# Two-batch AdaLN transformer block: modulated attention and a gated block-scaled MLP

A Trainium2 kernel in raw Bass, and a series of changes to it. Each change is traced through the code, then its result is given.

For each of two batches the kernel walks 256 head and key-tile pairs: PE writes scores in half units into three rotating PSUM slots, the vector engine takes row maxima, and the scalar engine writes exponentials into the eight-slot ring `e_v`. Seven tiles later PE accumulates each pair of tiles into the two banks of `acc` in four `attend` steps; the two row tiles swap banks between steps 1 and 2, with a wait on `half_attended` between them. When a head ends, the vector engine copies `acc[:, 0:512]` and the scalar engine copies `acc[:, 512:1024]` into `ost`, gpsimd splits the result in `split_head`, and DMAs store it. The same `acc` banks serve as `quarter[2]` and `quarter[3]` during preparation and as projection and MLP space at the end. Everything is ordered by counting semaphores, where `past(k)` names the count after increment number k + 1.

## The inputs

The reference program's inputs, by name, type and shape:

~~~text
L0_attn_x: float32 [2, 2048, 256]
L0_attn_query_proj: float32 [16, 16, 256]
L0_attn_key_proj: float32 [16, 16, 256]
L0_attn_value_proj: float32 [16, 64, 256]
L0_attn_output_proj: float32 [256, 16, 64]
L0_ffn_w_gate: float32 [704, 256]
L0_ffn_w_up: float32 [704, 256]
L0_ffn_w_down: float32 [256, 704]
L0_c: float32 [2, 256]
L0_wmod: float32 [256, 1536]
~~~

## The kernel

This version passes the check below. Parts that the changes do not touch are left out, as marked.

~~~python
import concourse.bass as bass
from concourse import mybir
from contextlib import ExitStack
F32 = mybir.dt.float32
F16 = mybir.dt.float16
BF16 = mybir.dt.bfloat16
I32 = mybir.dt.int32
F32R = mybir.dt.float32r
ALU = mybir.AluOpType
ACT = mybir.ActivationFunctionType
AX = mybir.AxisListType
B, N, D, H, VD, F = 2, 2048, 256, 16, 64, 704
HV = H * VD
P = 128
NT = N // P
EPS = 1e-5
BELOW_ONE = 1.0 - 2.0 ** -24
SNAP = 1.5 * 2.0 ** 22
EXPONENT = 0x7F800000
SQUARE = (2.0 ** 23 / 12.0) ** 0.5
FLOOR = 5461.0 * 1024.0
LEAST = 1e-30
GROUP = 4
NG = NT // GROUP
JT = H * NT
JG = JT // GROUP
UNITS = 2 * JT
LAG = 7
ERING = 8
EARLY = 9
FCH = 6
TILES = B * NT
QUADS = TILES // GROUP
V_AT, E_AT = 98272, 163808
WV_AT, WO_AT, OST_AT, VP_AT, WGU_AT, WQ_AT, WK_AT = 90080, 81888, 73696, 67552, 56288, 54240, 52192
HI_AT, ST_AT = 48096, 35808
class Tally:
    def __init__(self, sem, step=1):
        self.sem, self.step = sem, step
    def past(self, k):
        return self.sem, self.step * (k + 1)
class Own:
    def __init__(self, sem):
        self.sem, self.n = sem, 0
    def next(self):
        self.n += 1
        return self.sem, self.n
# ... lines 48 to 64 left out
def adaln_block(nc, x, cT, wmod, wq, wk, wv, wo, wgu, wd, out):
    ctx = ExitStack()
    with ctx:
        def sb(name, shape, dt=F32):
            return ctx.enter_context(nc.sbuf_tensor(name, shape, dt))
        def place(name, shape, at, dt=F32):
            return nc.alloc_sbuf_tensor_at(name, shape, dt, offset=at)
        def tally(name, step=1):
            return Tally(ctx.enter_context(nc.semaphore(name)), step)
        def own(name):
            return Own(ctx.enter_context(nc.semaphore(name)))
        pe, act, dve, pool, sp = nc.tensor, nc.scalar, nc.vector, nc.gpsimd, nc.sync
        qk_d = nc.dram_tensor("qk_parts", [B, 2, 2, 256, N], F16).ap()
        o_d = nc.dram_tensor("o_heads", [B, 2, HV, N], F32).ap()
        rows_d = nc.dram_tensor("mod_rows", [4, B, D], F32).ap()
# ... lines 80 to 126 left out
        slot = [ctx.enter_context(nc.psum_tensor(f"slot{i}", [P, 1024], F32)) for i in range(3)]
        acc = ctx.enter_context(nc.psum_tensor("acc", [P, 1024], F32))
        quarter = [slot[2][:, 0:512], slot[2][:, 512:1024], acc[:, 0:512], acc[:, 512:1024]]
        def region(tensor, at, *shape):
            size = 1
            for s in shape:
# ... lines 133 to 139 left out
        def blocks(ap):
            return ap.rearrange("p (a b) -> p a b", b=16)
        def wide(ap, nb):
            return ap.unsqueeze(2).to_broadcast([P, nb, 16])
# ... lines 144 to 194 left out
        def down_at(i):
            return acc[:, 512:512 + D] if i + 1 < TILES else acc[:, 0:D]
        def mix_range(i):
            return 0 if 0 <= i - 3 < TILES else F, F + D if 0 <= i - 1 < TILES else F
# ... lines 199 to 215 left out
        c_exp, wqk_high, wv_high, tok_out = tally("c_exp"), tally("wqk_high"), tally("wv_high"), tally("tok_out")
        part_high, v_act, gu_turned = tally("part_high"), tally("v_act"), tally("gu_turned")
        dn_turned, exped, cor_made, took_high = tally("dn_turned"), tally("exped"), tally("cor_made"), tally("took_high")
        wgu_high, wdb_high, xq_high, hq_high = tally("wgu_high"), tally("wdb_high"), tally("xq_high"), tally("hq_high")
        silu_made, mix_squared, zx_made = tally("silu_made"), tally("mix_squared"), tally("zx_made")
        c_silu, mod_cols, xn_made, var_made = tally("c_silu"), tally("mod_cols"), tally("xn_made"), tally("var_made")
        part_low, wqk_low, tok_low, v_dve = tally("part_low"), tally("wqk_low"), tally("tok_low"), tally("v_dve")
        most_made, ratio_made, even_made = tally("most_made"), tally("ratio_made"), tally("even_made")
        lines_made = tally("lines_made")
        rows_read, rows_made, gu_quant, dn_quant = tally("rows_read"), tally("rows_made"), tally("gu_quant"), tally("dn_quant")
        maxed, took_low = tally("maxed"), tally("took_low")
        wgu_low, wdb_low, x2_made, moments = tally("wgu_low"), tally("wdb_low"), tally("x2_made"), tally("moments")
        var2_made, hid_mul, out_made = tally("var2_made"), tally("hid_mul"), tally("out_made")
        mix_normal, mix_added, mix_snapped = tally("mix_normal"), tally("mix_added"), tally("mix_snapped")
        xq_low, hq_low = tally("xq_low"), tally("hq_low")
        dve_own = own("dve_own")
        mod_mm, rows_mm, tok_turned, qk_mm = tally("mod_mm"), tally("rows_mm"), tally("tok_turned"), tally("qk_mm")
        v_mm, gu_turn, dn_turn, scored = tally("v_mm"), tally("gu_turn"), tally("dn_turn"), tally("scored")
        half_attended = tally("half_attended")
        attended, bound_mm, proj_mm, x_turned = tally("attended"), tally("bound_mm"), tally("proj_mm"), tally("x_turned")
        gate_mm, up_mm, h_turned, down_mm = tally("gate_mm"), tally("up_mm"), tally("h_turned"), tally("down_mm")
        rstd2_made = tally("rstd2_made")
        uses, last_uses = bank_uses()
        def values_copied(b, i, c):
            if i < EARLY:
                return v_act.past(b * (NT + EARLY) + 2 * i + c)
            return v_dve.past(b * (NT - EARLY) + i - EARLY) if c else v_act.past(b * (NT + EARLY) + EARLY + i)
        def quarter_read(use):
            kind, n = use
            if kind == "qk":
                return part_low.past(n)
            if kind == "v":
                tile, c = divmod(n, 2)
                return values_copied(*divmod(tile, NT), c)
            if kind == "rows":
                return rows_read.past(n)
            if kind == "gu":
                return gu_turned.past(n)
            return dn_turned.past((0, 2, 3, 5)[n])
        def quarter_of(b, kind, n):
            return quarter[uses[b][kind, n][0]]
        def normalised(b, g):
            return xn_made.past(b * NG + g)
        def load_x(b, g):
            sp.dma_start(x_v[:, g * GROUP:(g + 1) * GROUP, :],
                         x_t[b][:, g * GROUP:(g + 1) * GROUP, :]).then_inc(got_x[g].sem, 16)
        def load_qk_weights():
            sp.dma_start(wq_s[:, :, :], wq.rearrange("(k p) n -> p k n", p=P)).then_inc(got_qkw.sem, 16)
            sp.dma_start(wk_s[:, :, :], wk.rearrange("(k p) n -> p k n", p=P)).then_inc(got_qkw.sem, 16)
        def load_stack(b, h):
            s = h % 2
            if h >= 2:
                sp.wait_ge(*scored.past(b * UNITS + 2 * ((h - 2) * NT + NT - 1) + 1))
            rows = slice(h * 16, h * 16 + 16)
            q, k = qk_d[b, 0, :, rows, :], qk_d[b, 1, :, rows, :]
            odd = q.rearrange("a r (f c n) -> c a r f n", c=2, n=512)
            for c in range(2):
                for t in range(2):
                    at = c * 64 + t * 32
                    sp.dma_start(stq[at:at + 32, s, :].rearrange("p (f n) -> p f n", n=512),
                                 odd[c]).then_inc(stack_in[s].sem, 16)
                    sp.dma_start(stk[at:at + 32, s, :], k[t:t + 1].to_broadcast([2, 16, N])).then_inc(stack_in[s].sem, 16)
        def store_head(b, h):
            sp.wait_ge(*head_split.past(4 * (b * H + h) + 3))
            for part, src in enumerate((ost_hi[:, :].bitcast(F32), ost[:, :])):
                for half in range(2):
                    sp.dma_start(o_d[b, part, h * VD:(h + 1) * VD, half * 1024:(half + 1) * 1024],
                                 src[half * VD:(half + 1) * VD, :]).then_inc(o_out.sem, 16)
        def load_heads(u):
            b, r = divmod(u, NT // 2)
            if u >= 2:
                sp.wait_ge(*proj_mm.past(2 * u - 3))
            sp.wait_ge(*o_out.past(b * H + H - 1))
            for part in range(2):
                sp.dma_start(o_r[:, u % 2, part].bitcast(F32),
                             o_d[b, part, :, r * 256:(r + 1) * 256].rearrange("(c p) n -> p c n", p=P)).then_inc(o_in[u % 2].sem, 16)
        def load_tokens(q):
            b, r = divmod(q, NG)
            if q >= 2:
                sp.wait_ge(*x2_made.past(GROUP * q - GROUP - 1))
            sp.dma_start(xi_r[q % 2], x_t[b][:, r * GROUP:(r + 1) * GROUP, :]).then_inc(x_in[q % 2].sem, 16)
        def sync_program():
# ... lines 298 to 305 left out
            for b in range(B):
                if b:
                    sp.wait_ge(*attended.past(b * JT - 1))
                    for i in range(2):
                        sp.dma_start(wd_r[i], wd[i * P:(i + 1) * P, :]).then_inc(got_wd.sem, 16)
# ... lines 311 to 329 left out
                for j in range(JT + LAG):
# ... lines 331 to 337 left out
                    if j == JT - 8 and b + 1 < B:
                        sp.wait_ge(*vp_made.past(b * JG + JG - 4))
                        for g in range(NG):
                            load_x(b + 1, g)
                    if j in (JT - 8, JT - 4) and b == B - 1:
                        q = (j - JT + 8) // 4
                        sp.wait_ge(*vp_made.past(b * JG + JG - 4 + q))
                        load_heads(q)
                    if j == JT and b == B - 1:
                        sp.wait_ge(*vp_made.past(b * JG + JG - 2))
                        for q in range(2):
                            load_tokens(q)
# ... lines 350 to 366 left out
        def products(o, pairs):
            for n, (xl, xh, wl, wh) in enumerate(pairs):
                for m, (a, w) in enumerate(((xh, wh), (xh, wl), (xl, wh))):
                    mm = pe.matmul(o, a, w, start=(n == 0 and m == 0), stop=(n == len(pairs) - 1 and m == 2))
            return mm
        def idle_turns(o, n):
            for _ in range(n):
                pe.transpose(o[:, 0:P], ident[:, :], ident[:, :])
        def turn_tokens(b, g):
# ... lines 376 to 379 left out
            elif b:
                pe.wait_ge(*exped.past(b * UNITS - 1))
            elif g == 1:
                pe.wait_ge(*ratio_made.past(0))
            if b == 0 and g == 0:
                pe.wait_ge(*made_ident.past(1))
            for k in range(2):
                for i in range(GROUP):
                    mm = pe.transpose(z[:, k * 512 + i * P:k * 512 + (i + 1) * P],
                                      xn_r[:, g, i, k * P:(k + 1) * P], ident[:, :])
            mm.then_inc(tok_turned.sem)
        def take_quarter(b, kind, n):
            q, before = uses[b][kind, n]
            if before:
                pe.wait_ge(*quarter_read(before))
            elif b == 0 and q < 2:
                pe.wait_ge(*mod_cols.past(0))
            elif b and q < 2:
                pe.wait_ge(*exped.past(b * UNITS - 1))
            elif b:
                pe.wait_ge(*(took_low if q == 2 else took_high).past(b * H - 1))
            return quarter[q]
        def bounds():
            pe.wait_ge(*wsq_made.past(0))
            pe.wait_ge(*most_made.past(0))
            for o in range(2):
                for r in range(2):
                    at = 4 * o + 2 * r
                    for k in range(2):
                        mm = pe.matmul(slot[1][:, at:at + 2], wsq[o][:, k, r * P:(r + 1) * P], most[:, 0, k, :],
                                       start=(k == 0), stop=(k == 1))
            mm.then_inc(bound_mm.sem)
        def queries_keys(b, g, r):
            w_lo, w_hi = (wq_lo, wq_hi) if r < 2 else (wk_lo, wk_hi)
            rows = r % 2
            o = take_quarter(b, "qk", (b * NG + g) * 4 + r)
            products(o, [(w_lo[:, k, rows * P:(rows + 1) * P], w_hi[:, k, rows * P:(rows + 1) * P],
                          hT_lo[g][:, k, :], hT_hi[g][:, k, :]) for k in range(2)]).then_inc(qk_mm.sem)
        def values(b, i, c):
            g, m = divmod(i, GROUP)
            o = take_quarter(b, "v", 2 * (b * NT + i) + c)
            products(o, [(hT_lo[g][:, k, m * P:(m + 1) * P], hT_hi[g][:, k, m * P:(m + 1) * P],
                          wv_lo[:, k, c * 512:(c + 1) * 512], wv_hi[:, k, c * 512:(c + 1) * 512])
                         for k in range(2)]).then_inc(v_mm.sem)
        def mod_rows_pe():
            pe.wait_ge(*got_mod2.past(0))
            pe.wait_ge(*lines_made.past(0))
            o = take_quarter(0, "rows", 0)
            for k in range(2):
                for t, v in enumerate(row_order):
                    mm = pe.matmul(o[32 * t:32 * t + 32, 0:D], lines[:, k].rearrange("p a b -> p (a b)"),
                                   wm[:, k, 512 + v * D:512 + (v + 1) * D], start=(k == 0), stop=(k == 1))
            mm.then_inc(rows_mm.sem)
        def turn_gate_up():
            pe.wait_ge(*gu_quant.past(1))
            for n in range(6):
                k, lo = n // 3, n % 3 * 4
                o = take_quarter(0, "gu", n)
                for j in range(min(4, 11 - lo)):
                    mm = pe.transpose(o[:, j * P:(j + 1) * P], wgu_r[:, lo + j, k * P:(k + 1) * P], ident[:, :])
                mm.then_inc(gu_turn.sem)
        def turn_down():
            pe.wait_ge(*dn_quant.past(1))
            for n in range(4):
                dt, lo, m = n // 2, (0, 4)[n % 2], (4, 2)[n % 2]
                o = take_quarter(1, "dn", n)
                for j in range(m):
                    w = min(P, F - (lo + j) * P)
                    mm = pe.transpose(o[0:w, j * P:(j + 1) * P],
                                      wd_r[dt][:, (lo + j) * P:(lo + j) * P + w], ident[:, :])
                mm.then_inc(dn_turn.sem)
        def prepare_pe(b):
            if b == 0:
# ... lines 453 to 474 left out
            else:
                turn_gate_up()
        def scores(b, j, half):
            h, i = divmod(j, NT)
            u = 2 * j + half
            s = u % 3
            if half == 0 and i == 0:
                pe.wait_ge(*stack_in[h % 2].past(b * (H // 2) + h // 2))
            if u >= 3:
                pe.wait_ge(*exped.past(b * UNITS + u - 3))
            elif s < 2:
                pe.wait_ge(*tok_out.past(b * NG + 2 + s))
            else:
                for q in range(2):
                    pe.wait_ge(*quarter_read(last_uses[b][q]))
            for c in range(2):
                for side in range(2):
                    mm = pe.matmul(slot[s][side * VD:(side + 1) * VD, c * 512:(c + 1) * 512],
                                   stk[c * 64:c * 64 + 64, h % 2, i * P + side * VD:i * P + (side + 1) * VD],
                                   stq[c * 64:c * 64 + 64, h % 2, half * 512:half * 512 + 512], start=True, stop=True)
            mm.then_inc(scored.sem)
        def attend(b, n):
            pair, step = divmod(n, 4)
            j = 2 * pair + step % 2
            last = step >= 2
            h, i = divmod(j, NT)
            g, gi = divmod(j, GROUP)
            if step == 0 and gi == 0:
                pe.wait_ge(*vp_made.past(b * JG + g))
            if step == 0 and i == 0 and h:
                pe.wait_ge(*took_low.past(b * H + h - 1))
                pe.wait_ge(*took_high.past(b * H + h - 1))
            elif step == 0 and i == 0:
                for q in range(2, 4):
                    pe.wait_ge(*quarter_read(last_uses[b][q]))
            if step == 2:
                pe.wait_ge(*half_attended.past(b * JT // 2 + pair))
            for side in range(2):
                c = (pair + last + side) % 2
                rows = slice(side * 64, side * 64 + 64)
                for half in range(2):
                    n0 = half * 1024 + c * 512
                    mm = pe.matmul(acc[half * VD:(half + 1) * VD, c * 512:(c + 1) * 512], vp[rows, g % 3, gi, half, :],
                                   e_v[rows, j % ERING, n0:n0 + 512], start=(i == 0 and not last),
                                   stop=(i == NT - 1 and last))
            if step == 1:
                mm.then_inc(half_attended.sem)
            if last:
                mm.then_inc(attended.sem)
        def project(i):
            u, r = divmod(i, 2)
            b = i // NT
            if r == 0:
                pe.wait_ge(*o_in[u % 2].past(u // 2))
            if i % NT == 0:
                pe.wait_ge(*wo_split.past(8 * b + 7))
            if i < 3:
                pe.wait_ge(*exped.past(B * UNITS - 1))
            elif i == 3:
                pe.wait_ge(*took_low.past(B * H - 1))
            else:
                pe.wait_ge(*x2_made.past(i - 1))
            products(proj[i], [(o_r[:, u % 2, 1, c, r * P:(r + 1) * P], o_r[:, u % 2, 0, c, r * P:(r + 1) * P],
                                wo_lo[b][:, c, :], wo_hi[b][:, c, :]) for c in range(8)]).then_inc(proj_mm.sem)
        def turn_x(i):
            pe.wait_ge(*in_scaled.past(i))
            if i:
                pe.wait_ge(*xq_low.past(i - 1))
            else:
                pe.wait_ge(*took_high.past(B * H - 1))
            for k in range(2):
                mm = pe.transpose(acc[:, 768 + k * P:768 + (k + 1) * P],
                                  mix_q[:, (i + 1) % 2, F + k * P:F + (k + 1) * P], ident[:, :])
            mm.then_inc(x_turned.sem)
        def down(i):
            b = i // NT
            pe.wait_ge(*hq_low.past(i))
            if i % NT == 0:
# ... lines 553 to 559 left out
        def turn_h(i):
            pe.wait_ge(*hid_scaled.past(i))
            if i:
                pe.wait_ge(*hq_low.past(i - 1))
            else:
                pe.wait_ge(*x2_made.past(2))
            for c in range(FCH):
                mm = pe.transpose(tp[:, c * P:(c + 1) * P], mix_q[:, (i + 3) % 2, c * P:(c + 1) * P], ident[:, :])
            mm.then_inc(h_turned.sem)
        def gate_up(i):
            pe.wait_ge(*xq_low.past(i))
# ... lines 571 to 576 left out
            for w in range(2):
                for c in range(2):
                    n0 = w * F + c * 352
                    mm = products(gu[w][:, c * 512:c * 512 + 352],
                                  [(xqT_lo[:, i % 2, k, :], xqT_hi[:, i % 2, k, :], wgu_lo[:, k, n0:n0 + 352],
                                    wgu_hi[k][:, n0:n0 + 352]) for k in range(2)])
                mm.then_inc((up_mm if w else gate_mm).sem)
        def tensor_program():
            pe.wait_ge(*made_ident.past(1))
            idle_turns(acc, 26)
            pe.wait_ge(*got_mod.past(0))
            pe.wait_ge(*c_silu.past(0))
            for j in range(4):
                for k in range(2):
                    mm = pe.matmul(slot[2][:, 2 * j:2 * j + 2], wm[:, k, j * P:(j + 1) * P], sc4[:, 1, k, :],
                                   start=(k == 0), stop=(k == 1))
            mm.then_inc(mod_mm.sem)
            idle_turns(acc, 6)
            for b in range(B):
                prepare_pe(b)
                for j in range(JT + LAG):
                    if j == JT + 3 and b == B - 1:
                        project(0)
                        project(1)
                    jv = j - LAG
                    begins = jv > 0 and jv % NT == 0
                    for half in range(2):
                        if j < JT:
                            scores(b, j, half)
                        if jv >= 0 and not begins:
                            attend(b, 2 * jv + half)
                    if begins:
                        attend(b, 2 * jv)
                        attend(b, 2 * jv + 1)
                    if j < NT - EARLY:
                        for c in range(2):
                            values(b, EARLY + j, c)
                    if b + 1 < B and j in (JT + 3, JT + 5):
                        turn_tokens(b + 1, (j - JT) // 2 - 1)
            project(2)
            for i in range(2, TILES + 4):
                if i <= TILES + 1:
                    turn_x(i - 2)
                if 4 <= i <= TILES + 2:
                    turn_h(i - 4)
                if i == TILES + 2:
                    pe.wait_ge(*hid_mul.past(TILES - 1))
                    idle_turns(slot[0], 30)
                    turn_h(TILES - 1)
                if i + 1 < TILES:
                    project(i + 1)
                if i <= TILES + 1:
# ... lines 629 to 631 left out
        def high(dst, src):
            return act.copy(dst, src)
        def take_tokens(b, g):
            z = slot[g % 2]
            act.wait_ge(*tok_turned.past(b * NG + g))
            if b == 0 and g == 0:
                act.wait_ge(*mod_cols.past(0))
            if b and g < 2:
                act.wait_ge(*attended.past(b * JT - 6 + g))
            for dst in (hT[g], hT_hi[g]):
                for k in range(2):
                    ins = act.activation(dst[:, k, :], z[:, k * 512:(k + 1) * 512], ACT.Identity,
                                         bias=sa[:, k, b:b + 1], scale=a1[:, k, b:b + 1])
            ins.then_inc(tok_out.sem)
        def part_act(b, g, r):
            n = (b * NG + g) * 4 + r
            act.wait_ge(*qk_mm.past(n))
            if g >= 2 or b:
                act.wait_ge(*part_out[g % 2][r].past((b * NG + g) // 2 - 1))
            if n == 0:
                act.wait_ge(*even_made.past(0))
            act.activation(part_r[g % 2][:, r, 0, :], quarter_of(b, "qk", n), ACT.Copy,
                           scale=even[:, r // 2, r % 2, b:b + 1]).then_inc(part_high.sem)
        def take_values_act(b, i):
            if i == 0:
                act.wait_ge(*normalised(b, NG - 1))
            if b == 0 and i == 4:
                act.wait_ge(*rows_mm.past(0))
            if b == 0 and i == 10:
                act.wait_ge(*rows_made.past(0))
            if b == 0 and i == 12:
                act.wait_ge(*rows_out.past(0))
            for c in range(2 if i < EARLY else 1):
                n = 2 * (b * NT + i) + c
                act.wait_ge(*v_mm.past(n))
                act.copy(v_sb[:, i * HV + c * 512:i * HV + (c + 1) * 512], quarter_of(b, "v", n)).then_inc(v_act.sem)
        def prepare_act(b):
            if b == 0:
# ... lines 670 to 675 left out
            else:
                act.wait_ge(*attended.past(b * JT - 1))
            for g in range(NG):
                for r in range(4):
# ... lines 680 to 689 left out
            if b == 0:
                for n in range(6):
                    k, lo = n // 3, n % 3 * 4
                    m = min(4, 11 - lo)
                    act.wait_ge(*gu_turn.past(n))
                    act.copy(wguT[:, k, lo * P:(lo + m) * P], quarter_of(b, "gu", n)[:, 0:m * P]).then_inc(gu_turned.sem)
            else:
                for n in range(4):
                    dt, lo = n // 2, (0, 4)[n % 2]
                    o = quarter_of(b, "dn", n)
                    act.wait_ge(*dn_turn.past(n))
                    for j, r, c in ((0, P, 4),) if lo == 0 else ((0, P, 1), (1, VD, 1)):
                        act.copy(wdT[0:r, lo + j:lo + j + c, dt * P:(dt + 1) * P],
                                 o[0:r, j * P:(j + c) * P].rearrange("p (a b) -> p a b", b=P)).then_inc(dn_turned.sem)
        def exponent(b, j, half):
            g, i = divmod(j, GROUP)
            u = 2 * j + half
            act.wait_ge(*maxed.past(b * UNITS + u))
            if half == 0 and j >= ERING:
                act.wait_ge(*attended.past(b * JT + j - ERING))
            act.activation(e_v[:, j % ERING, half * 1024:(half + 1) * 1024], slot[u % 3][:, :], ACT.Exp,
                           bias=nm[:, g % 4, i, half:half + 1], accum_out=ssum[:, g % 4, i, half:half + 1]).then_inc(exped.sem)
        def attend_act(b):
            act.wait_ge(*v_mm.past(2 * (b * NT + EARLY) - 1))
            for p in range(2):
                for r in range(4):
                    act.wait_ge(*part_out[p][r].past(b * NG // 2 + 1))
            for j in range(JT + LAG):
                jv = j - LAG
                if j == ERING - 2:
                    act.wait_ge(*v_mm.past(2 * (b * NT + 3 * GROUP) - 1))
                if j == ERING - 1:
                    act.wait_ge(*v_mm.past(2 * (b * NT + NT) - 1))
                if b + 1 < B and j in (JT + 4, JT + 6):
                    take_tokens(b + 1, (j - JT) // 2 - 2)
                for half in range(2):
                    if half == 1 and jv >= 0 and jv % NT == NT - 1:
                        h = jv // NT
                        act.wait_ge(*attended.past(b * JT + jv))
                        if b * H + h >= 1:
                            act.wait_ge(*o_out.past(b * H + h - 1))
                        act.copy(ost[:, 512:1024], acc[:, 512:1024]).then_inc(took_high.sem)
                    if j < JT:
                        exponent(b, j, half)
                    if half == 0 and j < NT - EARLY:
                        take_values_act(b, EARLY + j)
                    if half == 0 and j % GROUP == 0 and GROUP <= j <= JT:
                        g = j // GROUP - 1
                        act.wait_ge(*diff_made.past(b * JG + g))
                        act.activation(cor[:, g % 4], dlt[:, g % 4], ACT.Exp).then_inc(cor_made.sem)
                if j == JT + 2 and b == B - 1:
                    act.wait_ge(*vp_made.past(B * JG - 1))
                    for k in range(2):
                        high(wgu_hi[k][:, :], wguT[:, k, :]).then_inc(wgu_high.sem)
                    stretch(0)
                    square(1)
                    stretch(1)
        def split_down_act(b):
            act.wait_ge(*wd_folded.past(b * FCH + FCH - 1))
            high(wdb_hi[b][:, :, :], wdb[b][:, :, :]).then_inc(wdb_high.sem)
        def square(i):
            lo, hi = mix_range(i)
            act.wait_ge(*mix_normal.past(i - 1))
            act.activation(mix_sq[:, lo:hi], mix_n[:, lo:hi], ACT.Square, scale=SQUARE).then_inc(mix_squared.sem)
        def stretch(i):
            act.wait_ge(*rstd2_made.past(i))
            if i:
                act.wait_ge(*input_made.past(i - 1))
            act.activation(zx, x2_r[:, i % 7, :], ACT.Identity, bias=shift[:, i % 2:i % 2 + 1],
                           scale=rstd[:, i % 2, 0:1]).then_inc(zx_made.sem)
        def take_x(i):
            act.wait_ge(*x_turned.past(i))
            if i >= 2:
                act.wait_ge(*up_mm.past(i - 2))
            high(xqT_hi[:, i % 2].rearrange("p a b -> p (a b)"), acc[:, 768:1024]).then_inc(xq_high.sem)
        def take_h(i):
            act.wait_ge(*h_turned.past(i))
            if i >= 2:
                act.wait_ge(*down_mm.past(i - 2))
            high(hqT_hi[i % 2], tp[:, 0:768].rearrange("p (a b) -> p a b", b=D)).then_inc(hq_high.sem)
        def silu(i):
            act.wait_ge(*gate_mm.past(i))
            if i >= 2:
                act.wait_ge(*hid_mul.past(i - 2))
            act.activation(sg[:, i % 2, :].rearrange("p (a b) -> p a b", b=352),
                           gu[0][:, :].rearrange("p (a b) -> p a b", b=512)[:, :, 0:352], ACT.Silu).then_inc(silu_made.sem)
        def scalar_program():
            act.dma_start(sc4[:, 0], cT).then_inc(got_c.sem, 16)
            act.dma_start(wm[:, :, 0:512], wm_d[:, :, 0:512]).then_inc(got_mod.sem, 16)
            act.wait_ge(*got_c.past(0))
            act.activation(sc4[:, 1], sc4[:, 0], ACT.Exp, scale=-1.0).then_inc(c_exp.sem)
            for b in range(B):
                prepare_act(b)
                attend_act(b)
            act.wait_ge(*attended.past(B * JT - 1))
            for i in range(2, TILES + 4):
                if i <= TILES + 1:
# ... lines 787 to 799 left out
        def low(eng, dst, full, hi):
            return eng.tensor_tensor(dst, full, hi.bitcast(F32), ALU.subtract)
        def settle(ins):
            sem, n = dve_own.next()
            ins.then_inc(sem)
            dve.wait_ge(sem, n)
# ... lines 806 to 814 left out
        def normalise(b, g):
            dve.wait_ge(*rstd_made.past(b * NG + g))
            if b:
                dve.wait_ge(*attended.past(b * JT - 8 + g // 2))
            for i in range(GROUP):
                ins = dve.tensor_scalar(xn_r[:, g, i, :], x_v[:, g * GROUP + i, :], mv[:, g, i, 0:1],
                                        rstd[:, g, i:i + 1], ALU.subtract, ALU.mult)
            ins.then_inc(xn_made.sem)
        def low_tokens(b, g):
            dve.wait_ge(*tok_out.past(b * NG + g))
            low(dve, hT_lo[g][:, :, :], hT[g], hT_hi[g][:, :, :]).then_inc(tok_low.sem)
        def weight_step(b, n):
# ... lines 827 to 833 left out
            if n == 0 and b == 1:
                dve.wait_ge(*got_wd.past(0))
                dve.wait_ge(*o_out.past(H - 1))
            if s == 0:
                ins = dve.tensor_reduce(amax, blocks(src), AX.X, ALU.max, apply_absolute_value=True)
# ... lines 839 to 852 left out
            else:
                dve.tensor_tensor(blocks(src), blocks(xn), wide(scale, nb), ALU.mult).then_inc((dn_quant if b else gu_quant).sem)
                return
            settle(ins)
# ... lines 857 to 878 left out
        def part_dve(b, g, r):
            n = (b * NG + g) * 4 + r
            dve.wait_ge(*part_high.past(n))
            dve.scalar_tensor_tensor(part_r[g % 2][:, r, 1, :], quarter_of(b, "qk", n), even[:, r // 2, r % 2, b:b + 1],
                                     part_r[g % 2][:, r, 0, :], ALU.mult, ALU.subtract).then_inc(part_low.sem)
        def take_values_dve(b, i):
            tile = b * NT + i
            dve.wait_ge(*v_mm.past(2 * tile + 1))
            if b == 0 and i == 12:
                dve.wait_ge(*rows_out.past(0))
            if b == 0 and i == 13:
                dve.wait_ge(*gu_turn.past(5))
            if b and i == 10:
                dve.wait_ge(*dn_turn.past(3))
            dve.tensor_copy(v_sb[:, i * HV + 512:(i + 1) * HV], quarter_of(b, "v", 2 * tile + 1)).then_inc(v_dve.sem)
        def prepare_dve(b):
# ... lines 895 to 905 left out
            for g in range(NG):
                for r in range(4):
# ... lines 908 to 912 left out
                    if b == 0 and g == 0 and r == 3:
                        normalise(0, 3)
                    if b == 0 and g == NG - 1:
                        weight_step(b, step)
                        step += 1
                if g + 2 < NG:
                    low_tokens(b, g + 2)
            for s in range(step, 18):
                if b == 0 and s == 13:
                    mod_rows_dve()
                weight_step(b, s)
        def maximum(b, j, half):
            g, i = divmod(j, GROUP)
            u = 2 * j + half
            dve.wait_ge(*scored.past(b * UNITS + u))
            dve.tensor_reduce(nm[:, g % 4, i, half:half + 1], slot[u % 3][:, :], AX.X, ALU.max, negate=True).then_inc(maxed.sem)
        def attend_dve(b):
            for j in range(JT + LAG):
                jv = j - LAG
                for half in range(2):
                    if j < JT:
                        maximum(b, j, half)
                if jv >= 0 and jv % NT == NT - 1:
                    h = jv // NT
                    dve.wait_ge(*attended.past(b * JT + jv))
                    if b * H + h >= 1:
                        dve.wait_ge(*o_out.past(b * H + h - 1))
                    dve.tensor_copy(ost[:, 0:512], acc[:, 0:512]).then_inc(took_low.sem)
                if j < NT - EARLY:
                    take_values_dve(b, EARLY + j)
                if j == JT + 2 and b + 1 < B:
                    stats(b + 1, 0)
                    stats(b + 1, 1)
                    normalise(b + 1, 0)
                    normalise(b + 1, 1)
                    stats(b + 1, 2)
                    low_tokens(b + 1, 0)
                    stats(b + 1, 3)
                    normalise(b + 1, 2)
                if j == JT + 6 and b + 1 < B:
                    low_tokens(b + 1, 1)
                    normalise(b + 1, 3)
                if j == JT + 2 and b == B - 1:
                    dve.wait_ge(*wgu_high.past(1))
                    dve.wait_ge(*attended.past(B * JT - 5))
                    dve.wait_ge(*got_rows.past(0))
                    for i in range(2):
                        token_moments(i)
                        low(dve, wgu_lo[:, i, :], wguT[:, i, :], wgu_hi[i][:, :]).then_inc(wgu_low.sem)
                    mix_normalise(1)
                    mix_snap(1)
# ... lines 964 to 976 left out
        def hidden_product(i):
            dve.wait_ge(*up_mm.past(i))
            dve.wait_ge(*silu_made.past(i))
            dve.tensor_tensor(mix[:, 0:F].rearrange("p (a b) -> p a b", b=352),
                              sg[:, i % 2, :].rearrange("p (a b) -> p a b", b=352),
                              gu[1][:, :].rearrange("p (a b) -> p a b", b=512)[:, :, 0:352], ALU.mult).then_inc(hid_mul.sem)
# ... lines 983 to 999 left out
        def mix_snap(i):
            lo, hi = mix_range(i)
            dve.wait_ge(*mix_squared.past(i - 1))
            dve.scalar_tensor_tensor(mix_n[:, lo:hi], mix_sq[:, lo:hi], FLOOR, mix_n[:, lo:hi],
                                     ALU.add, ALU.add).then_inc(mix_added.sem)
            dve.wait_ge(*mix_added.past(i - 1))
            dve.scalar_tensor_tensor(mix_n[:, lo:hi], mix_sq[:, lo:hi], FLOOR, mix_n[:, lo:hi],
                                     ALU.add, ALU.subtract, reverse1=True).then_inc(mix_snapped.sem)
        def low_x(i):
            dve.wait_ge(*xq_high.past(i))
            low(dve, xqT_lo[:, i % 2].rearrange("p a b -> p (a b)"), acc[:, 768:1024],
                xqT_hi[:, i % 2].rearrange("p a b -> p (a b)")).then_inc(xq_low.sem)
        def low_h(i):
            dve.wait_ge(*hq_high.past(i))
            low(dve, hqT_lo[:, i % 2].rearrange("p (a c) b -> p a (c b)", a=3), tp[:, 0:768].rearrange("p (a b) -> p a b", b=D),
                hqT_hi[i % 2]).then_inc(hq_low.sem)
        def finish(i):
            dve.wait_ge(*down_mm.past(i))
            if i >= 3:
                dve.wait_ge(*out_out[i % 3].past(i // 3 - 1))
            dve.tensor_tensor(outb[:, i % 3, :], x2_r[:, i % 7, :], down_at(i), ALU.add).then_inc(out_made.sem)
        def split_down_dve(b):
            dve.wait_ge(*wdb_high.past(b))
            low(dve, wdb_lo[b][:, :, :], wdb[b][:, :, :], wdb_hi[b][:, :, :]).then_inc(wdb_low.sem)
# ... lines 1024 to 1065 left out
        def inverse_root(b, g):
            pool.wait_ge(*var_made.past(b * NG + g))
            if b == 0 and g == 0:
                pool.wait_ge(*made_half.past(0))
            pool.tensor_tensor(rstd[:, g, :], ve[:, g, :], mhalf[:, :], ALU.pow).then_inc(rstd_made.sem)
# ... lines 1071 to 1082 left out
        def split_head(b, h, p):
            if p == 0:
                pool.wait_ge(*took_low.past(b * H + h))
                pool.wait_ge(*took_high.past(b * H + h))
            part = slice(p * 256, (p + 1) * 256)
            sem, n = pool_own.next()
            pool.tensor_copy(ost_hi[:, part], ost[:, part]).then_inc(sem)
            pool.wait_ge(sem, n)
            low(pool, ost[:, part].bitcast(F32R), ost[:, part], ost_hi[:, part]).then_inc(head_split.sem)
        def fold_wd(b, c):
            if b == 0 and c == 0:
                pool.wait_ge(*dn_turned.past(5))
            pool.tensor_tensor(wdb[b][:, c, :], wdT[:, c, :], gb[:, b, :], ALU.mult).then_inc(wd_folded.sem)
# ... lines 1096 to 1107 left out
        def attend_pool(b):
            for j in range(JT + LAG):
                g = j // GROUP - 1
                s = g % 4
                if j % GROUP == 0 and GROUP <= j <= JT:
                    pool.wait_ge(*cor_made.past(b * JG + g))
                    sem, n = pool_own.next()
                    pool.tensor_tensor(wsum[:, s], cor[:, s], ssum[:, s], ALU.mult).then_inc(sem)
                    pool.wait_ge(sem, n)
                    sem, n = pool_own.next()
# ... lines 1118 to 1127 left out
                    if g >= 3:
                        pool.wait_ge(*attended.past(b * JT + GROUP * (g - 3) + GROUP - 1))
                    if h == 0:
                        for c in range(2):
                            pool.wait_ge(*values_copied(b, i0 + GROUP - 1, c))
                    if g == 0:
                        pool.wait_ge(*(dn_quant if b else gu_quant).past(1))
                    pool.tensor_tensor(
                        vp[:, g % 3],
                        v_v[:, i0:i0 + GROUP, h * VD:(h + 1) * VD].unsqueeze(2).to_broadcast([P, GROUP, 2, VD]),
                        fac[:, s].unsqueeze(3).to_broadcast([P, GROUP, 2, VD]), ALU.mult).then_inc(vp_made.sem)
                if j % GROUP == GROUP - 1 and j < JT:
                    g, s = j // GROUP, j // GROUP % 4
                    pool.wait_ge(*maxed.past(b * UNITS + 2 * j + 1))
                    if g >= 4:
                        pool.wait_ge(*cor_made.past(b * JG + g - 4))
                    pool.tensor_tensor(dlt[:, s, :, 0], nm[:, s, :, 1], nm[:, s, :, 0], ALU.subtract)
                    sem, n = pool_own.next()
                    pool.tensor_tensor(dlt[:, s, :, 1], nm[:, s, :, 0], nm[:, s, :, 1], ALU.subtract).then_inc(sem)
                    pool.wait_ge(sem, n)
                    pool.tensor_scalar(dlt[:, s], dlt[:, s], 0.0, None, ALU.min).then_inc(diff_made.sem)
                if j == JT + 2 and b + 1 < B:
                    for g in range(NG):
# ... lines 1151 to 1182 left out
        def spread_input(i):
            pool.wait_ge(*zx_made.past(i))
            pool.tensor_tensor(zx, zx, cb1[:, i // NT, :], ALU.mult).then_inc(spread.sem)
            pool.wait_ge(*spread.past(i))
            if i:
                pool.wait_ge(*mix_normal.past(i - 1))
            pool.tensor_tensor(mix[:, F:F + D], zx, sbr[:, i // NT, :], ALU.add).then_inc(input_made.sem)
# ... lines 1190 to 1202 left out
        def gpsimd_program():
# ... lines 1204 to 1214 left out
            for b in range(B):
                prepare_pool(b)
                attend_pool(b)
            pool.wait_ge(*attended.past(B * JT - 1))
            inverse_root2(2)
            for i in range(2, TILES + 3):
# ... lines 1221 to 1234 left out
_OUT = (B * N, D)
def kernel(**inputs):
# ... lines 1237 to 1254 left out
    for name, v in laid.items():
        v = _np.ascontiguousarray(v)
        arrays[f"in_{name}"] = v
        args.append(nc.dram_tensor(f"in_{name}", v.shape, _mybir.dt.from_np(v.dtype), kind="ExternalInput").ap())
    args.append(nc.dram_tensor("out_0", _OUT, _mybir.dt.float32, kind="ExternalOutput").ap())
# ... lines 1260 to 1263 left out
~~~

## The check

Each version is built for the chip and then run in the instruction-level simulator with its race detector on. The run must end, and the outputs must be finite and agree with the reference within bounds. A version can fail by a data race (a PSUM bank conflict among them), a semaphore race, a deadlock, NaN or inf, wrong values, a read of memory that it has not written, or a refusal by the build. The simulator fills memory that was never written with NaN and refuses most reads of bytes that still belong to an earlier tile.

## Change 1, to the kernel above

~~~diff
--- before.py
+++ after.py
@@ -397,7 +397,7 @@
             elif b and q < 2:
                 pe.wait_ge(*exped.past(b * UNITS - 1))
             elif b:
-                pe.wait_ge(*(took_low if q == 2 else took_high).past(b * H - 1))
+                pe.wait_ge(*took_high.past(b * H - 1))
             return quarter[q]
         def bounds():
             pe.wait_ge(*wsq_made.past(0))
@@ -531,7 +531,7 @@
             if i < 3:
                 pe.wait_ge(*exped.past(B * UNITS - 1))
             elif i == 3:
-                pe.wait_ge(*took_low.past(B * H - 1))
+                pe.wait_ge(*took_high.past(B * H - 1))
             else:
                 pe.wait_ge(*x2_made.past(i - 1))
             products(proj[i], [(o_r[:, u % 2, 1, c, r * P:(r + 1) * P], o_r[:, u % 2, 0, c, r * P:(r + 1) * P],
@@ -599,15 +599,15 @@
                         project(0)
                         project(1)
                     jv = j - LAG
-                    begins = jv > 0 and jv % NT == 0
+                    ends = jv % NT == NT - 1
                     for half in range(2):
                         if j < JT:
                             scores(b, j, half)
-                        if jv >= 0 and not begins:
+                        if jv >= 0 and not ends:
                             attend(b, 2 * jv + half)
-                    if begins:
-                        attend(b, 2 * jv)
-                        attend(b, 2 * jv + 1)
+                        if jv >= 0 and ends and half == 0:
+                            attend(b, 2 * jv)
+                            attend(b, 2 * jv + 1)
                     if j < NT - EARLY:
                         for c in range(2):
                             values(b, EARLY + j, c)
@@ -723,20 +723,22 @@
                 if b + 1 < B and j in (JT + 4, JT + 6):
                     take_tokens(b + 1, (j - JT) // 2 - 2)
                 for half in range(2):
-                    if half == 1 and jv >= 0 and jv % NT == NT - 1:
+                    if half == 0 and jv >= 0 and jv % NT == NT - 1:
                         h = jv // NT
                         act.wait_ge(*attended.past(b * JT + jv))
                         if b * H + h >= 1:
                             act.wait_ge(*o_out.past(b * H + h - 1))
-                        act.copy(ost[:, 512:1024], acc[:, 512:1024]).then_inc(took_high.sem)
+                        act.copy(ost[:, 512:1024], acc[:, 512:1024])
+                        act.wait_ge(*took_low.past(b * H + h))
+                        act.copy(ost[:, 256:512], acc[:, 256:512]).then_inc(took_high.sem)
+                    if half == 0 and j % GROUP == 0 and GROUP <= j <= JT:
+                        g = j // GROUP - 1
+                        act.wait_ge(*diff_made.past(b * JG + g))
+                        act.activation(cor[:, g % 4], dlt[:, g % 4], ACT.Exp).then_inc(cor_made.sem)
                     if j < JT:
                         exponent(b, j, half)
                     if half == 0 and j < NT - EARLY:
                         take_values_act(b, EARLY + j)
-                    if half == 0 and j % GROUP == 0 and GROUP <= j <= JT:
-                        g = j // GROUP - 1
-                        act.wait_ge(*diff_made.past(b * JG + g))
-                        act.activation(cor[:, g % 4], dlt[:, g % 4], ACT.Exp).then_inc(cor_made.sem)
                 if j == JT + 2 and b == B - 1:
                     act.wait_ge(*vp_made.past(B * JG - 1))
                     for k in range(2):
~~~

The change runs both attend steps of a head's last tile in half 0, has the scalar engine copy there, adds its copy of `acc[:, 256:512]` after `took_low`, moves two PE waits to `took_high`, and puts `cor` before `exponent`. Two things are to be checked: whether the two writers of `ost[:, 256:512]` are ordered, and whether `attended` and `took_low` can arrive before `exponent(b, j, 0)`.

`dve.tensor_copy(ost[:, 0:512], acc[:, 0:512])` fills columns 0 to 511 and increments `took_low`. The scalar engine rewrites columns 256 to 511 only after `act.wait_ge(*took_low.past(b * H + h))`, so both the two writes and the two reads of that bank are in sequence. `took_high` follows the second copy, and the Trainium skill (PSUM — Partial Sum Buffer) gives ScalarE a strict FIFO queue, so it stands for both copies. `split_head`, the next head's `attend`, `take_quarter` and `project(3)` all wait on it.

Take jv = 15, j = 22. The scalar engine has already issued exponents through unit 43. `scores(b, 22, 0)`, unit 44, waits for unit 41; both attend steps follow it, and `attended` reaches 16. `scores(b, 22, 1)`, unit 45, waits for unit 42, so both `maximum` calls finish and the vector copy gives `took_low`. Unit 44's exponent is needed for neither count. At j = 23, step 0 waits on copies made at j = 22. The earlier `cor` needs `maxed` only through tile j - 1. No circle forms.

Verdict: it passes the check.

Result: the version passed the check.

## Change 2, to the kernel above

~~~diff
--- before.py
+++ after.py
@@ -26,6 +26,8 @@
 JG = JT // GROUP
 UNITS = 2 * JT
 LAG = 7
+LEAD = 6
+BEHIND = 13
 ERING = 8
 EARLY = 9
 FCH = 6
@@ -397,7 +399,7 @@
             elif b and q < 2:
                 pe.wait_ge(*exped.past(b * UNITS - 1))
             elif b:
-                pe.wait_ge(*(took_low if q == 2 else took_high).past(b * H - 1))
+                pe.wait_ge(*took_high.past(b * H - 1))
             return quarter[q]
         def bounds():
             pe.wait_ge(*wsq_made.past(0))
@@ -531,7 +533,7 @@
             if i < 3:
                 pe.wait_ge(*exped.past(B * UNITS - 1))
             elif i == 3:
-                pe.wait_ge(*took_low.past(B * H - 1))
+                pe.wait_ge(*took_high.past(B * H - 1))
             else:
                 pe.wait_ge(*x2_made.past(i - 1))
             products(proj[i], [(o_r[:, u % 2, 1, c, r * P:(r + 1) * P], o_r[:, u % 2, 0, c, r * P:(r + 1) * P],
@@ -715,7 +717,7 @@
                 for r in range(4):
                     act.wait_ge(*part_out[p][r].past(b * NG // 2 + 1))
             for j in range(JT + LAG):
-                jv = j - LAG
+                jv = j - LEAD
                 if j == ERING - 2:
                     act.wait_ge(*v_mm.past(2 * (b * NT + 3 * GROUP) - 1))
                 if j == ERING - 1:
@@ -723,20 +725,22 @@
                 if b + 1 < B and j in (JT + 4, JT + 6):
                     take_tokens(b + 1, (j - JT) // 2 - 2)
                 for half in range(2):
-                    if half == 1 and jv >= 0 and jv % NT == NT - 1:
+                    if half == 1 and 0 <= jv < JT and jv % NT == NT - 1:
                         h = jv // NT
                         act.wait_ge(*attended.past(b * JT + jv))
                         if b * H + h >= 1:
                             act.wait_ge(*o_out.past(b * H + h - 1))
-                        act.copy(ost[:, 512:1024], acc[:, 512:1024]).then_inc(took_high.sem)
+                        act.copy(ost[:, 512:1024], acc[:, 512:1024])
+                        act.wait_ge(*took_low.past(b * H + h))
+                        act.copy(ost[:, 256:512], acc[:, 256:512]).then_inc(took_high.sem)
+                    if half == 0 and j % GROUP == 0 and GROUP <= j <= JT:
+                        g = j // GROUP - 1
+                        act.wait_ge(*diff_made.past(b * JG + g))
+                        act.activation(cor[:, g % 4], dlt[:, g % 4], ACT.Exp).then_inc(cor_made.sem)
                     if j < JT:
                         exponent(b, j, half)
                     if half == 0 and j < NT - EARLY:
                         take_values_act(b, EARLY + j)
-                    if half == 0 and j % GROUP == 0 and GROUP <= j <= JT:
-                        g = j // GROUP - 1
-                        act.wait_ge(*diff_made.past(b * JG + g))
-                        act.activation(cor[:, g % 4], dlt[:, g % 4], ACT.Exp).then_inc(cor_made.sem)
                 if j == JT + 2 and b == B - 1:
                     act.wait_ge(*vp_made.past(B * JG - 1))
                     for k in range(2):
@@ -928,16 +932,16 @@
             dve.tensor_reduce(nm[:, g % 4, i, half:half + 1], slot[u % 3][:, :], AX.X, ALU.max, negate=True).then_inc(maxed.sem)
         def attend_dve(b):
             for j in range(JT + LAG):
-                jv = j - LAG
+                jv = j - LEAD
                 for half in range(2):
                     if j < JT:
                         maximum(b, j, half)
-                if jv >= 0 and jv % NT == NT - 1:
+                if 0 <= jv < JT and jv % NT == NT - 1:
                     h = jv // NT
                     dve.wait_ge(*attended.past(b * JT + jv))
                     if b * H + h >= 1:
                         dve.wait_ge(*o_out.past(b * H + h - 1))
-                    dve.tensor_copy(ost[:, 0:512], acc[:, 0:512]).then_inc(took_low.sem)
+                    dve.tensor_copy(ost[:, 0:256], acc[:, 0:256]).then_inc(took_low.sem)
                 if j < NT - EARLY:
                     take_values_dve(b, EARLY + j)
                 if j == JT + 2 and b + 1 < B:
~~~

The change drains `acc` at `LEAD` on the scalar and vector engines while PE keeps `LAG`, gives columns 256 to 511 to the scalar engine, moves two PE waits to `took_high`, and puts `cor` before `exponent`. Two things are to be checked: whether PE can reach the awaited `attended` count without a later `exponent` or `maximum`, and whether `took_high` covers every read of `acc[:, 0:512]`.

In the first head the copies now stand at j = 21, where jv = 21 - 6 = 15. PE brings `attended` to 16 at its own j = 22, half 1, behind `scores(b, 22, 0)` and `scores(b, 22, 1)`. These are units 44 and 45, and they wait for exponents 41 and 42. The scalar engine issued `exponent(b, 21, 0)`, unit 42, in half 0, before its wait in half 1. The vector engine ran the maxima of units 42 and 43 before its own wait. Neither exponent 43 nor maximum 44 is needed, so PE gets through. For a batch's last head, j = 261, no scores remain.

The vector engine reads `acc[:, 0:256]` and increments `took_low`. The scalar engine reads `acc[:, 512:1024]`, waits for that `took_low` count, reads `acc[:, 256:512]`, and then increments `took_high`. One `took_high` count therefore follows both reads of the lower bank. `take_quarter` and `project(3)` wait on it; the next head's `attend` and `split_head` wait on both counts. The three copies fill all 1024 columns of `ost`.

Verdict: it passes the check.

Result: the version passed the check.

## Change 3, on top of change 1

~~~diff
--- before.py
+++ after.py
@@ -231,7 +231,7 @@
         dve_own = own("dve_own")
         mod_mm, rows_mm, tok_turned, qk_mm = tally("mod_mm"), tally("rows_mm"), tally("tok_turned"), tally("qk_mm")
         v_mm, gu_turn, dn_turn, scored = tally("v_mm"), tally("gu_turn"), tally("dn_turn"), tally("scored")
-        half_attended = tally("half_attended")
+        half_attended, front_attended = tally("half_attended"), tally("front_attended")
         attended, bound_mm, proj_mm, x_turned = tally("attended"), tally("bound_mm"), tally("proj_mm"), tally("x_turned")
         gate_mm, up_mm, h_turned, down_mm = tally("gate_mm"), tally("up_mm"), tally("h_turned"), tally("down_mm")
         rstd2_made = tally("rstd2_made")
@@ -521,6 +521,30 @@
                 mm.then_inc(half_attended.sem)
             if last:
                 mm.then_inc(attended.sem)
+        def attend_part(b, n, part):
+            pair, step = divmod(n, 4)
+            j = 2 * pair + step % 2
+            last = step >= 2
+            h, i = divmod(j, NT)
+            g, gi = divmod(j, GROUP)
+            if step == 2 and part == 0:
+                pe.wait_ge(*front_attended.past(b * H + h))
+            if step == 2 and part == 1:
+                pe.wait_ge(*half_attended.past(b * JT // 2 + pair))
+            for side in range(2):
+                c = (pair + last + side) % 2
+                rows = slice(side * 64, side * 64 + 64)
+                at = c * 512 + part * 256
+                for half in range(2):
+                    n0 = half * 1024 + at
+                    mm = pe.matmul(acc[half * VD:(half + 1) * VD, at:at + 256], vp[rows, g % 3, gi, half, :],
+                                   e_v[rows, j % ERING, n0:n0 + 256], start=False, stop=(i == NT - 1 and last))
+            if step == 1 and part == 0:
+                mm.then_inc(front_attended.sem)
+            if step == 1 and part == 1:
+                mm.then_inc(half_attended.sem)
+            if last and part == 1:
+                mm.then_inc(attended.sem)
         def project(i):
             u, r = divmod(i, 2)
             b = i // NT
@@ -598,16 +622,21 @@
                     if j == JT + 3 and b == B - 1:
                         project(0)
                         project(1)
-                    jv = j - LAG
-                    ends = jv % NT == NT - 1
                     for half in range(2):
+                        n = 2 * (j - LAG) + half
+                        left = 2 * NT - 1 - n % (2 * NT)
                         if j < JT:
                             scores(b, j, half)
-                        if jv >= 0 and not ends:
-                            attend(b, 2 * jv + half)
-                        if jv >= 0 and ends and half == 0:
-                            attend(b, 2 * jv)
-                            attend(b, 2 * jv + 1)
+                        if n < 0 or left == 0:
+                            continue
+                        if left in (1, 2, 3):
+                            attend_part(b, n, 1)
+                        else:
+                            attend(b, n)
+                        if left in (2, 3, 4):
+                            attend_part(b, n + 1, 0)
+                        if left == 1:
+                            attend(b, n + 1)
                     if j < NT - EARLY:
                         for c in range(2):
                             values(b, EARLY + j, c)
@@ -934,12 +963,12 @@
                 for half in range(2):
                     if j < JT:
                         maximum(b, j, half)
-                if jv >= 0 and jv % NT == NT - 1:
-                    h = jv // NT
-                    dve.wait_ge(*attended.past(b * JT + jv))
-                    if b * H + h >= 1:
-                        dve.wait_ge(*o_out.past(b * H + h - 1))
-                    dve.tensor_copy(ost[:, 0:512], acc[:, 0:512]).then_inc(took_low.sem)
+                    if half == 0 and jv >= 0 and jv % NT == NT - 1:
+                        h = jv // NT
+                        dve.wait_ge(*attended.past(b * JT + jv))
+                        if b * H + h >= 1:
+                            dve.wait_ge(*o_out.past(b * H + h - 1))
+                        dve.tensor_copy(ost[:, 0:256], acc[:, 0:256]).then_inc(took_low.sem)
                 if j < NT - EARLY:
                     take_values_dve(b, EARLY + j)
                 if j == JT + 2 and b + 1 < B:
~~~

The change splits late attend steps of each head into 256-column parts with `attend_part` and `front_attended`, and has the vector engine copy only `acc[:, 0:256]`, after `maximum(b, j, 0)`. Two things are to be checked: whether step 2 matmuls start only after the step 1 writes they must follow, and whether every column part of each step is accumulated once before `attended` releases the copies.

In head 0, pair 7 holds tiles 14 and 15, steps n = 28 to 31. By `c = (pair + last + side) % 2`, step 1 sends rows 64 to 127 into `acc[:, 0:512]`, and step 2 sends rows 0 to 63 there. At j = 21, half 1, n = 29 and `left` is 2, so PE issues `attend_part(b, 29, 1)` and then `attend_part(b, 30, 0)`. The second waits only on `front_attended`, which `attend_part(b, 29, 0)` incremented one half earlier.

So step 1's side 1 matmul into `acc[:, 256:512]` is unordered against step 2's first matmul into `acc[:, 0:256]`. The columns differ, but the 512-column bank and partitions 0 to 63 are the same. The Trainium skill (PSUM — Partial Sum Buffer) says different row tiles cannot access one bank at once and leaves the ordering to software; a chip can collide here.

Part 0 of steps 28, 29 and 30 comes at n = 27, 28 and 29, part 1 at n = 28, 29 and 30, and step 31 whole at n = 30. Each part is accumulated once and `attended` reaches 16, but the bank race stands.

Verdict: it fails with a data race.

Result: the version failed with a data race.

~~~text
PsumBankConflict: PSUM bank conflict (core 0): PE WRITE(acc) and the earlier PE WRITE(acc) both use PSUM bank 6, partitions 0-31, and nothing orders them: the earlier instruction is PE instruction #715 and engine PE is only synchronized with PE instructions through #708. PSUM collision: two Tensor Engine matmuls from different row tiles (stationary operands at SBUF partitions 64 and 0, tiling mode 64x64) write the same PSUM bank quadrant (partitions 0-63 and 0-63) without ordering. The PE array runs different row tiles of one tiling mode concurrently; on trn2 this is NRT error 1004 (PSUM_COLLISION) at 4 or more fp32 columns per matmul and silently wrong sums at 1-2 columns. Order the two with a semaphore wait, or put them on different banks. (neuron-cc's scheduler fences such pairs, in a pass concourse does not run; Tile serializes the accesses to each PSUM bank.)
[cut]
~~~

## Change 4, on top of change 2

~~~diff
--- before.py
+++ after.py
@@ -600,16 +600,14 @@
                     if j == JT + 3 and b == B - 1:
                         project(0)
                         project(1)
-                    jv = j - LAG
-                    begins = jv > 0 and jv % NT == 0
                     for half in range(2):
+                        n = 2 * j + half - BEHIND
                         if j < JT:
                             scores(b, j, half)
-                        if jv >= 0 and not begins:
-                            attend(b, 2 * jv + half)
-                    if begins:
-                        attend(b, 2 * jv)
-                        attend(b, 2 * jv + 1)
+                        if n == 1:
+                            attend(b, 0)
+                        if 1 <= n < UNITS:
+                            attend(b, n)
                     if j < NT - EARLY:
                         for c in range(2):
                             values(b, EARLY + j, c)
@@ -741,6 +739,10 @@
                         exponent(b, j, half)
                     if half == 0 and j < NT - EARLY:
                         take_values_act(b, EARLY + j)
+                    if half == 0 and j % GROUP == 0 and GROUP <= j <= JT:
+                        g = j // GROUP - 1
+                        act.wait_ge(*diff_made.past(b * JG + g))
+                        act.activation(cor[:, g % 4], dlt[:, g % 4], ACT.Exp).then_inc(cor_made.sem)
                 if j == JT + 2 and b == B - 1:
                     act.wait_ge(*vp_made.past(B * JG - 1))
                     for k in range(2):
~~~

The change schedules PE's attend steps by `n = 2 * j + half - BEHIND` and adds a `cor` activation with a `cor_made` increment after `exponent`, keeping the one before it. Two things are to be checked: whether each `cor_made` count awaited in `attend_pool` means that group's `cor` is final and its `dlt` free, and whether the new order meets each `attended` wait without a cycle.

At j = 4 the scalar engine runs group 0's `cor` activation on both sides of `exponent(b, 4, 0)`. Both write `cor[:, 0]` and both increment `cor_made`. `attend_pool` waits for `cor_made.past(0)`, a count of 1, which the first one gives, and reads `cor[:, 0]` into `wsum`. The second activation waits only on `diff_made.past(0)`, already reached, so its write is unordered against that read: a data race.

That rewrite stores equal values, since `dlt[:, 0]` is unchanged. The counts, however, are also off: group 1 waits for 2, which group 0's duplicate supplies, so gpsimd can read `cor[:, 1]` unwritten, and the `past(b * JG + g - 4)` guard on `dlt` drifts too. Group 0's pair is met first, at j = 4.

n = 31 falls at j = 22, half 0, behind unit 44, which waits for exponent 41. The scalar engine waits for `attended` 16 at j = 21 with unit 42 issued, so the count arrives. n = 32 then waits for copies made at j = 21. The order closes no cycle.

Verdict: it fails with a data race.

Result: the version failed with a data race.

~~~text
RaceCondition: Single-core race (core 0)
WRITE(cor) without proper synchronization with prior op READ(cor) which is Pool instruction #30, but this WRITE is only synchronized with Pool instructions through #29.
Prior Instruction I-21707 :  PL TensorTensor wait:S[cor_made]>=1 out=[dt.float32@wsum_set:[[32, 128], [1, 8]]] in=[dt.float32@cor_set:[[32, 128], [1, 8]], dt.float32@ssum_set:[[32, 128], [1, 8]]] op=AluOpType.mult  update:S[pool_own]++1
Current Instruction I-14309 : ACT Activation wait:S[diff_made]>=1 out=[dt.float32@cor_set:[[32, 128], [1, 8]]] in=[dt.float32@dlt_set:[[32, 128], [1, 8]], 0, 1, 0] func=ActivationFunctionType.Exp  update:S[cor_made]++1
~~~

## Change 5, to the kernel above

~~~diff
--- before.py
+++ after.py
@@ -397,7 +397,7 @@
             elif b and q < 2:
                 pe.wait_ge(*exped.past(b * UNITS - 1))
             elif b:
-                pe.wait_ge(*(took_low if q == 2 else took_high).past(b * H - 1))
+                pe.wait_ge(*took_high.past(b * H - 1))
             return quarter[q]
         def bounds():
             pe.wait_ge(*wsq_made.past(0))
~~~

The change makes `take_quarter` wait on `took_high` for both `quarter[2]` and `quarter[3]` at their first use in the second batch, where `quarter[2]` waited on `took_low`. Two things are to be checked: whether the vector engine's last read of `acc[:, 0:512]` is complete before PE first writes `quarter[2]`, and whether the scalar engine's read of `acc[:, 512:1024]` is complete before PE first writes `quarter[3]`.

`quarter[2]` is `acc[:, 0:512]`. Its last reader in batch 0 is `dve.tensor_copy(ost[:, 0:512], acc[:, 0:512])` for head 15, at j = 262, which brings `took_low` to 16. The sixteenth `took_high` comes from `act.copy(ost[:, 512:1024], acc[:, 512:1024])` in the same trip. Each engine waits on its own for `attended.past(255)` and `o_out.past(14)`, and neither waits for the other.

`took_high` can thus reach 16 while the vector copy is still reading, or before it starts. The vector work for the second batch's first token group does not stand in: `low_tokens(b + 1, 0)` is issued at `j == JT + 2`, four trips before the copy. PE's first matmul into `quarter[2]` is unordered against that read. The Trainium skill (PSUM — Partial Sum Buffer) describes such a same-bank access as a collision with wrong data, so a chip is harmed too.

`quarter[3]` is `acc[:, 512:1024]`. Its reader is the scalar copy that increments `took_high`, and the wait for 16 covers it. That place holds, but the lower bank is a data race.

Verdict: it fails with a data race.

Result: the version failed with a data race.

~~~text
PsumBankConflict: PSUM bank conflict (core 0): PE WRITE(acc) and the earlier DVE READ(acc) both use PSUM bank 6, partitions 0-31, and nothing orders them: the earlier instruction is DVE instruction #697 and engine PE is only synchronized with DVE instructions through #683. Two engines may not access one 2048-byte PSUM bank within the same 32-partition quadrant at the same time, reads included and whether or not their bytes overlap (here partitions 0-127 on DVE and 0-127 on PE): the bank is one single-ported RAM per partition and the hardware does not arbitrate. On trn2 the NEFF runs to completion and NRT reports TRAINIUM_NC_ERROR_TYPE_PSUM_COLLISION (NRT_EXEC_COMPLETED_WITH_ERR, code 1004), a colliding read can return corrupted data and a colliding Activation or DVE write is mostly dropped; measured for every pairing of a PE write, an Activation read or write and a DVE read or write in one block, clean across quadrants and across banks. Order the two with a semaphore wait, or put them on different banks. (neuron-cc's scheduler fences such pairs, in a pass concourse does not run; Tile serializes the accesses to each PSUM bank.)
[cut]
~~~
